# A change to a kernel

A Trainium2 kernel in raw Bass. Each change is traced through the code before it is run; then its result is given, and at the end why.

## The inputs

The reference program's inputs, by name, type and shape:

~~~text
x: float32 [1250, 512]
src: int32 [20000]
dst: int32 [20000]
edge_weight: float32 [20000]
L0_gnn_W1: float32 [512, 512]
L0_gnn_b1: float32 [512]
L0_gnn_W2: float32 [512, 512]
L0_gnn_b2: float32 [512]
L0_gnn_W_ih: float32 [1536, 512]
L0_gnn_W_hh: float32 [1536, 512]
L0_gnn_b_ih: float32 [1536]
L0_gnn_b_hh: float32 [1536]
L0_gnn_W_fc: float32 [512, 512]
L0_gnn_b_fc: float32 [512]
L1_gnn_W1: float32 [512, 512]
L1_gnn_b1: float32 [512]
L1_gnn_gamma: float32 [512]
L1_gnn_beta: float32 [512]
L1_gnn_W2: float32 [512, 512]
L1_gnn_b2: float32 [512]
L2_gnn_gate_W: float32 [512, 4]
L2_gnn_gate_b: float32 [4]
L2_gnn_Wl: float32 [4, 2, 512, 512]
L2_gnn_bl: float32 [4, 2, 512]
L2_gnn_Wr: float32 [4, 2, 512, 512]
L3_gnn_W: float32 [512, 512]
~~~

## The kernel

This version passes the check below. Parts that the changes do not touch are left out, as marked.

~~~python
from contextlib import ExitStack
import concourse.bass as bass
from concourse import mybir
ACT = mybir.ActivationFunctionType
ALU = mybir.AluOpType
AX = mybir.AxisListType
F32 = mybir.dt.float32
F16 = mybir.dt.float16
BF16 = mybir.dt.bfloat16
I32 = mybir.dt.int32
N, D, E = 1250, 512, 20000
P = 128
NP, NT = 125, 10
KT = D // P
EP, ET = 125, 160
EH = ET // 2
WD = 25
NW = N // WD
NCH = [(0, 417), (417, 834), (834, 1250)]
NE = 4
LN_EPS = 1e-5
HS = 4096.0
ROUND = 1.5 * 2.0 ** 24
XS, MS = 2.0 ** 10, 2.0 ** 15
L2_STEPS = 24
WSLOT = KT * D
def layout(nc, io):
    ctx = ExitStack()
    with ctx:
        def sb(name, shape, dt=F32):
            return ctx.enter_context(nc.sbuf_tensor(name, shape, dt))
        def sem(name):
            return ctx.enter_context(nc.semaphore(name))
        adj = sb("adj", [P, NT * N])
        big = sb("big", [P, (N + 1) * 12])
# ... lines 36 to 39 left out
        ws = sb("ws", [P, 2 * WSLOT])
        psum = ctx.enter_context(nc.psum_tensor("psum", [P, 8, 512], F32))
        adj_v = adj[:].rearrange("p (t n) -> p t n", n=N)
        wt_v = big[:, 0:NT * N].rearrange("p (t n) -> p t n", n=N)
# ... lines 44 to 46 left out
        invdeg_row = big[:, tail + N:tail + 2 * N]
# ... lines 48 to 50 left out
        fc_bias = r2_f[:, 4400:4400 + D]
        def weight(ap):
            return ap.rearrange("p (k n) -> p k n", k=KT)
        def wslot(i):
            return weight(ws[:, i * WSLOT:(i + 1) * WSLOT])
# ... lines 56 to 59 left out
        agg_x = [a.bitcast(F16).rearrange("p (a n) -> p a n", a=2) for a in
                 (big[:, tail:tail + N], big[:, tail + N:tail + 2 * N], adj[:, at:at + N], adj[:, at + N:at + 2 * N])]
        l2_bias = adj[:, at + 2 * N:at + 2 * N + D]
        at += 2 * N + D
        l2_tmp = [adj[0:NP, at + i * D:at + (i + 1) * D] for i in range(2)]
        layer1_f32 = [adj[:, at + i * D:at + (i + 1) * D] for i in range(2)]
        l2w16 = [adj[:, i * WSLOT:(i + 1) * WSLOT].bitcast(F16).rearrange("p (a k n) -> p a k n", a=2, k=KT) for i in range(4)]
        mean16 = big[:, 0:NT * N].bitcast(F16).rearrange("p (t a n) -> p t a n", t=NT, a=2)
        rows16 = hn_f.bitcast(F16).rearrange("p (t a n) -> p t a n", t=NT, a=2)
        r1_16 = r1[:].rearrange("p k n -> p (k n)").bitcast(F16).rearrange("p (a k n) -> p a k n", a=2, k=KT)
        r2_16 = r2_f.bitcast(F16).rearrange("p (a k n) -> p a k n", a=2, k=KT)
        mean_f32 = ws[0:NP, 0:N]
        iota16 = r2_f[:, 0:625].bitcast(F16)
        src_hot = r2_f[:, 625:625 * 3].bitcast(BF16).rearrange("p (h n) -> p h n", h=2)
        dst_hot = r2_f[:, 3125:3225].bitcast(BF16).rearrange("p (h n) -> p h n", h=2)
# ... lines 75 to 91 left out
        ones = sb("ones", [P, P])
        bounds = sb("bounds", [1, 4, NW], I32)
        inv_col = sb("inv_col", [P, NT])
        bcol = sb("bcol_sb", [P, 56])
        b1c, b2c, bihc, bhhc = bcol[:, 0:4], bcol[:, 4:8], bcol[:, 8:20], bcol[:, 20:32]
        gamc, betc, blc = bcol[:, 32:36], bcol[:, 36:40], bcol[:, 40:56]
        gate_w = sb("gate_w", [P, KT, NE])
# ... lines 99 to 118 left out
        minus_half = sb("minus_half", [P, 1])
        ebias = sb("ebias", [P, KT])
        warm = sb("warm", [P, 1])
        top = sb("top", [P, 6])
        esc = sb("esc", [P, 8])
        d_cnt = nc.dram_tensor("edge_counts", [NT, NP, N], F32, kind="Internal").ap()
        d_wt = nc.dram_tensor("edge_weights", [NT, NP, N], F32, kind="Internal").ap()
        d_adj = nc.dram_tensor("adj_rows", [NT, NP, N], F32, kind="Internal").ap()
        d_invdeg = nc.dram_tensor("invdeg", [NP, N], F32, kind="Internal").ap()
        sems = {}
        def s(name):
            if name not in sems:
                sems[name] = sem(name)
            return sems[name]
        block = ctx.enter_context(nc.Block())
        def w_rows(dst_ap, src):
            return dst_ap, src.rearrange("(k p) n -> p k n", p=P)
        def tiles(ap):
            return ap.rearrange("t p n -> p t n")
        @block.sync
        def _(sp):
# ... lines 140 to 154 left out
            sp.wait_ge(s("win_weights"), NW + 2)
            sp.dma_start(tiles(d_wt), wt_v[0:NP]).then_inc(s("wt_out"), 16)
            sp.wait_ge(s("invdeg_ready"), 1)
            sp.dma_start(d_invdeg, invdeg_row[0:NP]).then_inc(s("invdeg_out"), 16)
            sp.wait_ge(s("tr_stored"), 3 * NT)
            sp.dma_start(tiles(d_adj), wt_v[0:NP]).then_inc(s("adj_out"), 16)
            sp.wait_ge(s("h2_done"), NT)
            for g, place in enumerate((weight(whh[0]), weight(whh[1]), wslot(1))):
# ... lines 163 to 176 left out
            for c in range(2):
                sp.wait_ge(s(f"gru_put{c}"), N + 1)
            sp.dma_start(l1_bias, io["l1_b1"].partition_broadcast(P)).then_inc(s("l1b1_in"), 16)
            sp.dma_start(invdeg_row[0:NP], d_invdeg).then_inc(s("invdeg_in"), 16)
            sp.wait_ge(s("cnt_out0"), 16)
            sp.wait_ge(s("cnt_out1"), 16)
            sp.dma_start(wt_v[0:NP], tiles(d_cnt)).then_inc(s("cnt_in"), 16)
            sp.wait_ge(s("l1h1_stored"), NT)
            sp.dma_start(l1_bias, io["l1_b2"].partition_broadcast(P)).then_inc(s("l1b2_in"), 16)
            def l2_weights(e, layer):
                for m, name in enumerate((f"Wl{layer}", f"Wr{layer}")):
                    sp.dma_start(wslot(m), io[name][bass.ds(e, 1)].rearrange("e (k p) n -> p (e k) n", p=P)).then_inc(s(f"ew{layer}_in"), 16)
            sp.wait_ge(s("l1h2_done"), NT)
            sp.wait_ge(s("mean_ready"), NT)
            l2_weights(0, 0)
            with sp.Fori(0, NE) as e:
                sp.wait_ge(s("ew0_split"), e + 1)
                l2_weights(e, 1)
                sp.wait_ge(s("eout_stored"), e * NT)
                sp.dma_start(l2_bias, io["bl1"][bass.ds(e, 1)].rearrange("e d -> (e d)").partition_broadcast(P)).then_inc(s("eb_in"), 16)
                sp.wait_ge(s("ew1_split"), e + 1)
                l2_weights(sp.snap((e + 1) % NE), 0)
            sp.wait_ge(s("ew0_split"), NE + 1)
            sp.dma_start(*w_rows(wslot(0), io["l3_W"])).then_inc(s("l3w_in"), 16)
            sp.wait_ge(s("eadd"), NE * NT)
            sp.wait_ge(s("wt_out"), 16)
            sp.dma_start(adj_v[0:NP], tiles(d_wt)).then_inc(s("wt_in"), 16)
# ... lines 204 to 208 left out
        def _(pool):
# ... lines 210 to 212 left out
            pool.memset(minus_half[:], -0.5).then_inc(s("const"), 1)
            pool.memset(big[:, N * 12:], 0.0).then_inc(s("const"), 1)
            pool.wait_ge(s("ident0"), 1)
            pool.affine_select(out=ident[:], in_=ident[:], compare_op=ALU.not_equal, fill=1.0, base=0,
# ... lines 217 to 223 left out
            with pool.Fori(0, NW // 2) as i:
                for u in range(2):
# ... lines 226 to 231 left out
                    pool.wait_ge(s("parts_sum"), w + 1)
                    pool.tensor_copy(wt_v[0:NP, :, bass.ds(w * WD, WD)], c[:, :, 0:WD]).then_inc(s("win_weights"), 1)
            pool.wait_ge(s("deg1_col"), 1)
            pool.tensor_tensor(inv_col[0:NP], inv_col[0:NP], minus_half[0:NP, 0:1].to_broadcast([NP, NT]), ALU.pow).then_inc(s("inv_col_ready"), 1)
            pool.wait_ge(s("top_part"), 1)
            pool.partition_all_reduce(wmax[:, 7:8], wmax[:, 6:7], P, bass.bass_isa.ReduceOp.max).then_inc(s("top_all"), 1)
            for c in range(2):
                pool.sem_inc(s(f"gru_kept{c}"), 2)
            with pool.Fori(0, N // 2) as i:
                for u in range(2):
                    t = 2 * i + u
                    for c in range(2):
                        pool.wait_ge(s(f"gru_upd{c}"), t + 1)
                        pool.tensor_copy(r1[:, 2 * c:2 * c + 2, bass.ds(t, 1)], upd[:, 1 - u, c, 2:14:7]).then_inc(s(f"gru_kept{c}"), 1)
            def roots(n0, n1):
                for n in range(n0, n1):
                    p = slice(0, P) if NT <= n < NT + KT else slice(0, NP)
                    pool.wait_ge(s("var"), n + 1)
                    pool.tensor_tensor(mv[p, 2:3], mv[p, 2:3], minus_half[p, 0:1], ALU.pow).then_inc(s("root"), 1)
            roots(0, 2 * NT + KT)
            pool.wait_ge(s("top_part"), 2)
            pool.partition_all_reduce(top[:, 4:5], top[:, 5:6], P, bass.bass_isa.ReduceOp.max).then_inc(s("top_all"), 1)
            for n in range(2 * NE + 1):
                pool.wait_ge(s("top_part"), n + 3)
                pool.partition_all_reduce(top[:, 3:4], top[:, 2:3], P, bass.bass_isa.ReduceOp.max).then_inc(s("top_all"), 1)
            roots(2 * NT + KT, 4 * NT + KT)
        @block.tensor
        def _(pe):
            mm = nc.tensor.matmul
            def out_rows(i, bank0, done, stored, base=0):
                if i >= 4:
                    pe.wait_ge(s(stored), base + i - 3)
                return psum[:, bank0 + i % 4]
            def rows_product(name, bank0, cols, w, base=0, before=None):
                for t in range(NT):
                    if before:
                        before(t)
                    o = out_rows(t, bank0, None, f"{name}_stored", base)
                    for k in range(KT):
                        m = mm(o[0:NP], cols[:, k, t * NP:(t + 1) * NP], w[:, k], start=(k == 0), stop=(k == KT - 1))
                    m.then_inc(s(f"{name}_done"), 1)
            def agg_cols(name, bank0, rows, mat):
                i = 0
                for f in range(KT):
                    for n0, n1 in NCH:
                        o = out_rows(i, bank0, None, f"{name}_stored")
                        for t in range(NT):
                            m = mm(o[:, 0:n1 - n0], rows[0:NP, t, f * P:(f + 1) * P], mat[0:NP, t, n0:n1],
                                   start=(t == 0), stop=(t == NT - 1))
                        m.then_inc(s(f"{name}_done"), 1)
                        i += 1
            def turn(name, t, bank0):
                pe.wait_ge(s(f"{name}_ln"), t + 1)
                if t >= 4:
                    pe.wait_ge(s(f"{name}_turned"), t - 3)
                for k in range(KT):
                    m = nc.tensor.transpose(psum[:, bank0 + t % 4, k * NP:(k + 1) * NP], xr[0:NP, t, k * P:(k + 1) * P], ident[0:NP, 0:NP])
                m.then_inc(s(f"{name}_turn"), 1)
# ... lines 290 to 336 left out
            def inv_everywhere(h1_tile):
                if h1_tile == 2:
                    pe.wait_ge(s("inv_col_ready"), 1)
                    for t in range(NT):
                        m = mm(psum[:, 4 + t // 4, (t % 4) * NP:(t % 4 + 1) * NP], inv_col[0:NP, t:t + 1].to_broadcast([NP, P]), ident[0:NP, 0:NP],
                               start=True, stop=True, skip_group_check=True)
                    m.then_inc(s("inv_rows"), 1)
# ... lines 344 to 375 left out
            def gru_gate(u, c, kc, g, pieces=every):
                for j, k in pieces:
                    at = (4 if g == 2 else 3) * j
                    for part in range(2):
                        m = mm(psum[:, 4 * c + g, at:at + 2], whh16[g][:, part, 2 * kc + k, (2 * c + j) * P:(2 * c + j + 1) * P],
                               h16[:, u, kc, k], start=(kc == 0 and j == 0 and k == 0 and part == 0),
                               stop=(kc == 1 and k == 1 and part == 1), skip_group_check=True)
                return m
# ... lines 384 to 432 left out
            m.then_inc(s("logits"), 1)
            def mm_parts(o, a, b, start, stop):
                for i, (pa, pb) in enumerate(((0, 0), (0, 1), (1, 0))):
                    m = mm(o, a(pa), b(pb), start=start and i == 0, stop=stop and i == 2)
                return m
            pe.wait_ge(s("mean_ready"), NT)
            pe.wait_ge(s("x_split"), NT)
            i = 0
            for f in range(KT):
                for n0, n1 in NCH:
                    o = out_rows(i, 4, None, "aggx_stored")
                    for t in range(NT):
                        m = mm_parts(o[:, 0:n1 - n0], lambda a: rows16[0:NP, t, a, f * P:(f + 1) * P], lambda a: mean16[0:NP, t, a, n0:n1],
                                     t == 0, t == NT - 1)
                    m.then_inc(s("aggx_done"), 1)
                    i += 1
            pe.wait_ge(s("aggx_stored"), 12)
            pe.wait_ge(s("x_split"), NT + KT)
            pe.wait_ge(s("gates_read"), 1)
            with pe.Fori(0, NE // 2) as ei:
                for u in range(2):
                    e = 2 * ei + u
                    b0, b1 = (0, 4) if u == 0 else (4, 0)
                    pe.wait_ge(s("ew0_split"), e + 1)
                    i = 0
# ... lines 458 to 466 left out
                    pe.wait_ge(s("ew1_split"), e + 1)
                    pe.wait_ge(s("eout_stored"), e * NT)
                    for t in range(NT):
                        o = out_rows(t, b1, None, "u_stored", e * NT)
                        for k in range(KT):
                            m = mm_parts(o[0:NP], lambda a: r1_16[:, a, k, t * NP:(t + 1) * NP], lambda a: l2w16[2][:, a, k], k == 0, k == KT - 1)
                        m.then_inc(s("u_done"), 1)
                    for d in range(NT):
                        o = out_rows(d, b0, None, "eout_stored", e * NT)
                        for k in range(KT):
                            mm_parts(o[0:NP], lambda a: r1_16[:, a, k, d * NP:(d + 1) * NP], lambda a: l2w16[3][:, a, k], k == 0, False)
                        if d == 0:
                            pe.wait_ge(s("u_stored"), e * NT + NT)
                        for t in range(NT):
                            m = mm_parts(o[0:NP], lambda a: mean16[0:NP, t, a, d * NP:(d + 1) * NP], lambda a: rows16[0:NP, t, a], False, t == NT - 1)
                        m.then_inc(s("eout_done"), 1)
            for t in range(NT):
                turn("l2", t, 0)
# ... lines 485 to 495 left out
        def _(act):
# ... lines 497 to 509 left out
            def take_rows(name, bank0, base=0):
                for t in range(NT):
                    act.wait_ge(s(f"{name}_done"), base + t + 1)
                    nc.scalar.copy(hn[0:NP, t], psum[0:NP, bank0 + t % 4]).then_inc(s(f"{name}_stored"), 1)
            def take_turned(name, bank0, to=r2):
                for t in range(NT):
                    act.wait_ge(s(f"{name}_turn"), t + 1)
                    nc.scalar.copy(to[:, :, t * NP:(t + 1) * NP], psum[:, bank0 + t % 4, 0:4 * NP].rearrange("p (k n) -> p k n", k=KT)).then_inc(s(f"{name}_turned"), 1)
            act.wait_ge(s("const"), 9)
            nc.scalar.copy(warm[:], ident[:, 0:1]).then_inc(s("warm"), 1)
            act.sem_inc(s("win_read"), 2)
            with act.Fori(0, NW // 2) as i:
                for u in range(2):
                    w = 2 * i + u
                    acc = psum[0:NP, 2 * u:2 * u + 2, 0:500].rearrange("p b (t c) -> p b t c", c=100)
                    act.wait_ge(s("win_done"), w + 1)
                    nc.scalar.copy(adj_v[0:NP, :, bass.ds(w * WD, WD)].rearrange("p (b t) c -> p b t c", b=2), acc[:, :, :, 0:WD]).then_inc(s("win_counts"), 1)
                    act.wait_ge(s("win_weights"), w + 1)
                    nc.scalar.copy(cparts[u][0:NP].rearrange("p (b t) c -> p b t c", b=2), acc[:, :, :, WD:4 * WD]).then_inc(s("parts_ready"), 1)
                    act.wait_ge(s("parts_ready"), w + 1)
                    act.sem_inc(s("win_read"), 1)
# ... lines 531 to 539 left out
            def put(t, c, g):
                columns = psum[:, 4 * c + 2, 3:8:4] if g == 2 else psum[:, 4 * c + g, 2:6:3]
                return nc.scalar.copy(columns, big[:, bass.ds(t * 12 + c * 6 + 2 * g, 2)])
# ... lines 543 to 549 left out
                    def gate_r(c):
                        act.wait_ge(s(f"gru_r_sum{c}"), t + 1)
                        nc.scalar.activation(mul_n[:, c, 3:8:4], sum_rz[:, c, 0, 2:6:3], ACT.Sigmoid).then_inc(s(f"gru_r{c}"), 1)
                    def gate_z(c):
                        act.wait_ge(s(f"gru_z_sum{c}"), t + 1)
                        nc.scalar.activation(upd_mul[:, c, 2:14:7], sum_rz[:, c, 1, 2:6:3], ACT.Sigmoid).then_inc(s(f"gru_z{c}"), 1)
                    def gate_n(c):
                        act.wait_ge(s(f"gru_n_sum{c}"), t + 1)
                        nc.scalar.activation(upd_add[:, c, 0:14:7], sum_n[:, c, 3:8:4], ACT.Tanh).then_inc(s(f"gru_n{c}"), 1)
# ... lines 559 to 572 left out
            for f in range(KT):
                act.wait_ge(s("bn_ready"), f + 1)
                nc.scalar.activation(r1[:, f], r1[:, f], ACT.Relu, scale=bnc[:, 0, f:f + 1], bias=bnc[:, 1, f:f + 1]).then_inc(s("l1norm"), 1)
            take_turned("l1out", 4, r1)
            act.wait_ge(s("l1out_done"), NT)
            for t in range(NT):
                act.wait_ge(s("l1out_ln"), t + 1)
                nc.scalar.activation(rows16[0:NP, t, 0], xr[0:NP, t], ACT.Copy, scale=XS).then_inc(s("x_hi"), 1)
            act.wait_ge(s("l1out_turned"), NT)
            for k in range(KT):
                nc.scalar.activation(r2_16[:, 0, k], r1[:, k], ACT.Copy, scale=XS).then_inc(s("x_hi"), 1)
            act.wait_ge(s("gate_in"), 1)
            nc.scalar.activation(gates[0:NP], gates[0:NP], ACT.Exp).then_inc(s("gate_exp"), 1)
            act.wait_ge(s("mean_ready"), NT)
            i = 0
            for f in range(KT):
                for n0, n1 in NCH:
                    act.wait_ge(s("aggx_done"), i + 1)
                    nc.scalar.activation(agg_x[f][:, 0, n0:n1], psum[:, 4 + i % 4, 0:n1 - n0], ACT.Copy, scale=1.0 / MS).then_inc(s("part_hi"), 1)
                    i += 1
            act.wait_ge(s("x_split"), NT + KT)
            with act.Fori(0, NE // 2) as ei:
                for u in range(2):
                    e = 2 * ei + u
                    b0, b1 = (0, 4) if u == 0 else (4, 0)
                    act.wait_ge(s("ew0_split"), e + 1)
                    nc.scalar.copy(ebias[:], blc[:, bass.ds(e * KT, KT)]).then_inc(s("ebias"), 1)
                    act.wait_ge(s("ebias"), 2 * e + 1)
                    nc.scalar.activation(ebias[:], ebias[:], ACT.Copy, scale=esc[:, 1:2]).then_inc(s("ebias"), 1)
                    act.wait_ge(s("ebias"), 2 * e + 2)
                    act.wait_ge(s("eadd"), e * NT)
                    i = 0
                    for f in range(KT):
                        for n0, n1 in NCH:
# ... lines 607 to 609 left out
                            for to in (layer1_f32[i % 2][:, 0:n1 - n0], r1_16[:, 0, f, n0:n1]):
                                m = nc.scalar.activation(to, psum[:, b0 + i % 4, 0:n1 - n0], ACT.Relu, scale=esc[:, 3:4], bias=ebias[:, f:f + 1])
                            m.then_inc(s("layer1_stored"), 1)
                            i += 1
                    for t in range(NT):
                        act.wait_ge(s("u_done"), e * NT + t + 1)
                        nc.scalar.activation(rows16[0:NP, t, 0], psum[0:NP, b1 + t % 4], ACT.Copy, scale=1.0 / MS).then_inc(s("part_hi"), 1)
            take_turned("l2", 0)
            take_rows("z", 4)
        @block.vector
        def _(dve):
            v = nc.vector
            linked, roots = [0], [0]
            def link(ins):
                linked[0] += 1
                ins.then_inc(s("dve_link"), 1)
                dve.wait_ge(s("dve_link"), linked[0])
            def ln_rows(t, name):
                x = xr[0:NP, t]
                link(v.bn_stats(stat[0:NP, 0], x))
                link(v.bn_aggr(mv[0:NP, 0:2], stat[0:NP, 0]))
                roots[0] += 1
                v.tensor_scalar(mv[0:NP, 2:3], mv[0:NP, 1:2], LN_EPS, None, ALU.add).then_inc(s("var"), 1)
                dve.wait_ge(s("root"), roots[0])
                v.tensor_scalar(x, x, mv[0:NP, 0:1], mv[0:NP, 2:3], ALU.subtract, ALU.mult).then_inc(s(name), 1)
            dve.wait_ge(s("edges_in"), 48)
            link(v.tensor_copy(e_stage[0:EH, 0:2], e_int[0:EH]))
# ... lines 637 to 697 left out
            for c, (n0, n1) in enumerate(NCH):
                dve.wait_ge(s("deg"), c + 1)
                v.tensor_scalar(inv_row[:, n0:n1], psum[:, 4 + c, 0:n1 - n0], 1.0, None, ALU.add).then_inc(s("deg1"), 1)
                link(v.tensor_scalar(invdeg_row[:, n0:n1], psum[:, 4 + c, 0:n1 - n0], 1.0, None, ALU.max))
            dve.wait_ge(s("deg1_turn"), 1)
            v.tensor_copy(inv_col[0:NP], psum[0:NP, 7, 0:NT]).then_inc(s("deg1_col"), 1)
            link(v.reciprocal(invdeg_row, invdeg_row))
            dve.sem_inc(s("invdeg_ready"), 1)
            dve.wait_ge(s("inv_rows"), 1)
            for b in range(3):
                n0, n1 = 4 * NP * b, min(4 * NP * (b + 1), N)
# ... lines 709 to 716 left out
            for d in range(NT):
                for q in range(3):
                    n = 3 * d + q
                    dve.wait_ge(s("tr_done"), n + 1)
                    width = min(4, NT - 4 * q) * NP
                    v.tensor_copy(wt_v[0:NP, d, 4 * q * NP:4 * q * NP + width], psum[0:NP, n % 4, 0:width]).then_inc(s("tr_stored"), 1)
            dve.wait_ge(s("whh_in"), 48)
            for g, place in enumerate((whh[0], whh[1], ws[:, WSLOT:2 * WSLOT])):
# ... lines 725 to 729 left out
            dve.sem_inc(s("top_part"), 1)
            dve.wait_ge(s("top_all"), 1)
            link(v.tensor_scalar(wmax[:, 7:8], wmax[:, 7:8], 2.0 ** -60, None, ALU.max))
            bits = wmax[:, 7:8].bitcast(I32)
# ... lines 734 to 740 left out
            def split(g, source):
                flat = whh[g].bitcast(F16)
                hi, lo = flat[:, 0:WSLOT], flat[:, WSLOT:2 * WSLOT]
                sc = scw[:, 1:2] if g == 1 else scw[:, 0:1]
                link(v.tensor_scalar(hi, source, sc, None, ALU.mult))
                link(v.scalar_tensor_tensor(out=lo, in0=source, scalar=sc, in1=hi, op0=ALU.mult, op1=ALU.subtract))
                dve.sem_inc(s("whh_split"), 1)
# ... lines 748 to 756 left out
            dve.wait_ge(s("adj_out"), 16)
            dve.wait_ge(s("invdeg_out"), 16)
            i = 0
            for g in range(3):
# ... lines 761 to 792 left out
            signs_v = signs[:].rearrange("p (j a) -> p j a", a=2)
            def sevens(ap):
                return ap.rearrange("p (j a) -> p j a", a=7)
            def scan_rz(t, c, g):
                dve.wait_ge(s(f"gru_{'rz'[g]}_mm{c}"), t + 1)
                v.tensor_tensor_scan(sum_rz[:, c, g], mul_rz[:], psum[:, 4 * c + g, 0:6], 0.0, ALU.mult, ALU.add).then_inc(s(f"gru_{'rz'[g]}_sum{c}"), 1)
            def scan_n(t, c):
                dve.wait_ge(s(f"gru_n_mm{c}"), t + 1)
                dve.wait_ge(s(f"gru_r{c}"), t + 1)
                v.tensor_tensor_scan(sum_n[:, c], mul_n[:, c], psum[:, 4 * c + 2, 0:8], 0.0, ALU.mult, ALU.add).then_inc(s(f"gru_n_sum{c}"), 1)
            def update(t, u, c):
                dve.wait_ge(s(f"gru_kept{c}"), t + 1)
                dve.wait_ge(s(f"gru_fresh{c}"), t + 1)
                for gate in "zn" if c == 0 else "nz":
                    dve.wait_ge(s(f"gru_{gate}{c}"), t + 1)
                v.tensor_tensor_scan(upd[:, 1 - u, c], upd_mul[:, c], upd_add[:, c], 0.0, ALU.mult, ALU.add).then_inc(s(f"gru_upd{c}"), 1)
            def parts(t, u, c):
                dve.wait_ge(s(f"gru_upd{c}"), t + 1)
                new = sevens(upd[:, 1 - u, c])
                v.tensor_tensor(h16[:, 1 - u, c], new[:, :, 3:6:2], new[:, :, 5:7], ALU.subtract).then_inc(s(f"gru_state{c}"), 1)
                v.tensor_tensor(sevens(upd_add[:, c])[:, :, 1:3], new[:, :, 2:3].broadcast_to([P, 2, 2]), signs_v, ALU.mult).then_inc(s(f"gru_fresh{c}"), 1)
            with dve.Fori(0, N // 2) as i:
# ... lines 815 to 835 left out
            dve.wait_ge(s("cnt_in"), 16)
            dve.wait_ge(s("invdeg_in"), 16)
            for t in range(NT):
                link(v.scalar_tensor_tensor(out=mean_f32, in0=wt_v[0:NP, t], scalar=MS, in1=invdeg_row[0:NP], op0=ALU.mult, op1=ALU.mult))
                link(v.tensor_copy(mean16[0:NP, t, 0], mean_f32))
                v.tensor_tensor(mean16[0:NP, t, 1], mean_f32, mean16[0:NP, t, 0], ALU.subtract).then_inc(s("mean_ready"), 1)
                dve.wait_ge(s("mean_ready"), t + 1)
            for f in range(KT):
                for c, (n0, n1) in enumerate(NCH):
                    dve.wait_ge(s("l1agg_stored"), 3 * f + c + 1)
                    link(v.bn_stats(stat[:, c], r1[:, f, n0:n1]))
# ... lines 847 to 860 left out
                v.tensor_tensor(xr[0:NP, t], psum[0:NP, t % 4], xr[0:NP, t], ALU.add).then_inc(s("l1out_stored"), 1)
                dve.wait_ge(s("l1out_stored"), t + 1)
                ln_rows(t, "l1out_ln")
            for t in range(NT):
                dve.wait_ge(s("x_hi"), t + 1)
                v.scalar_tensor_tensor(out=rows16[0:NP, t, 1], in0=xr[0:NP, t], scalar=XS, in1=rows16[0:NP, t, 0], op0=ALU.mult, op1=ALU.subtract).then_inc(s("x_split"), 1)
            expert, steps = [None], [0]
            def step(ins):
                if expert[0] is None:
                    link(ins)
                else:
                    steps[0] += 1
                    ins.then_inc(s("l2_link"), 1)
                    dve.wait_ge(s("l2_link"), expert[0] * L2_STEPS + steps[0])
            def power(to, of, shift):
                step(v.tensor_scalar(to.bitcast(I32), of.bitcast(I32), 0x7F800000, None, ALU.bitwise_and))
                step(v.tensor_scalar(to.bitcast(I32), to.bitcast(I32), -1.0, (shift + 2 * 127) * one, ALU.mult, ALU.add))
            def largest(layer, n_in, part):
                if part == 0:
                    dve.wait_ge(s(f"ew{layer}_in"), n_in)
                    step(v.tensor_reduce(top[:, 0:1], ws[:], AX.X, ALU.max))
                else:
                    step(v.tensor_reduce(top[:, 1:2], ws[:], AX.X, ALU.min))
                    step(v.tensor_scalar(top[:, 1:2], top[:, 1:2], -1.0, None, ALU.mult))
                    v.tensor_tensor(top[:, 2:3], top[:, 0:1], top[:, 1:2], ALU.max).then_inc(s("top_part"), 1)
            def scales(layer, n_all):
                dve.wait_ge(s("top_all"), n_all)
                step(v.tensor_scalar(top[:, 3:4], top[:, 3:4], 2.0 ** -60, None, ALU.max))
                if layer == 0:
                    step(v.tensor_scalar(top[:, 5:6], top[:, 3:4], 2.0 * D, top[:, 4:5], ALU.mult, ALU.add))
                    power(esc[:, 0:1], top[:, 3:4], 13)
                    power(esc[:, 1:2], top[:, 5:6], 10)
                    step(v.tensor_scalar(esc[:, 5:6].bitcast(I32), esc[:, 0:1].bitcast(I32), -1.0, 2 * 127 * one, ALU.mult, ALU.add))
                    step(v.scalar_tensor_tensor(out=esc[:, 3:4], in0=esc[:, 5:6], scalar=1.0 / XS, in1=esc[:, 1:2], op0=ALU.mult, op1=ALU.mult))
                else:
                    power(esc[:, 2:3], top[:, 3:4], 9)
                    for a, b in ((5, 1), (6, 2)):
                        step(v.tensor_scalar(esc[:, a:a + 1].bitcast(I32), esc[:, b:b + 1].bitcast(I32), -1.0, 2 * 127 * one, ALU.mult, ALU.add))
                    step(v.tensor_tensor(esc[:, 4:5], esc[:, 5:6], esc[:, 6:7], ALU.mult))
            def split_weight(layer, m):
                to = l2w16[2 * layer + m]
                scale = esc[:, 2 * layer:2 * layer + 1]
                step(v.tensor_scalar(to[:, 0], wslot(m), scale, None, ALU.mult))
                last = v.scalar_tensor_tensor(out=to[:, 1], in0=wslot(m), scalar=scale, in1=to[:, 0], op0=ALU.mult, op1=ALU.subtract)
                if m == 1:
                    last.then_inc(s(f"ew{layer}_split"), 1)
            link(v.tensor_reduce(top[:, 0:1], blc, AX.X, ALU.max))
            link(v.tensor_reduce(top[:, 1:2], blc, AX.X, ALU.min))
            link(v.tensor_scalar(top[:, 1:2], top[:, 1:2], -1.0, None, ALU.mult))
            v.tensor_tensor(top[:, 5:6], top[:, 0:1], top[:, 1:2], ALU.max).then_inc(s("top_part"), 1)
            dve.wait_ge(s("top_all"), 2)
            for part in range(2):
                largest(0, 32, part)
            dve.wait_ge(s("logits"), 1)
# ... lines 915 to 931 left out
            for k in range(KT):
                dve.wait_ge(s("x_hi"), NT + k + 1)
                v.scalar_tensor_tensor(out=r2_16[:, 1, k], in0=r1[:, k], scalar=XS, in1=r2_16[:, 0, k], op0=ALU.mult, op1=ALU.subtract).then_inc(s("x_split"), 1)
            scales(0, 3)
            i = 0
            for f in range(KT):
                for n0, n1 in NCH:
                    dve.wait_ge(s("part_hi"), i + 1)
                    v.scalar_tensor_tensor(out=agg_x[f][:, 1, n0:n1], in0=psum[:, 4 + i % 4, 0:n1 - n0], scalar=1.0 / MS,
                                           in1=agg_x[f][:, 0, n0:n1], op0=ALU.mult, op1=ALU.subtract).then_inc(s("aggx_stored"), 1)
                    if i in (2, 5):
                        split_weight(0, i // 3)
                    i += 1
            with dve.Fori(0, NE // 2) as ei:
                for u in range(2):
                    e = 2 * ei + u
# ... lines 948 to 950 left out
                    for f in range(KT):
                        for n0, n1 in NCH:
                            dve.wait_ge(s("layer1_stored"), e * 12 + i + 1)
                            v.tensor_tensor(r1_16[:, 1, f, n0:n1], layer1_f32[i % 2][:, 0:n1 - n0], r1_16[:, 0, f, n0:n1], ALU.subtract).then_inc(s("layer1_split"), 1)
                            if i in (4, 5):
                                largest(1, e * 32 + 32, i - 4)
                            if i == 7:
                                scales(1, 2 * e + 4)
                            if i in (8, 10):
                                split_weight(1, i // 2 - 4)
                            i += 1
                    for t in range(NT):
                        dve.wait_ge(s("part_hi"), 12 + e * NT + t + 1)
                        v.scalar_tensor_tensor(out=rows16[0:NP, t, 1], in0=psum[0:NP, b1 + t % 4], scalar=1.0 / MS, in1=rows16[0:NP, t, 0],
                                               op0=ALU.mult, op1=ALU.subtract).then_inc(s("u_stored"), 1)
                    dve.wait_ge(s("eb_in"), e * 16 + 16)
                    for t in range(NT):
                        tmp = l2_tmp[t % 2]
                        dve.wait_ge(s("eout_done"), e * NT + t + 1)
                        v.scalar_tensor_tensor(out=tmp, in0=psum[0:NP, b0 + t % 4], scalar=esc[0:NP, 4:5], in1=l2_bias[0:NP], op0=ALU.mult, op1=ALU.add).then_inc(s("eout_stored"), 1)
                        dve.wait_ge(s("eout_stored"), e * NT + t + 1)
                        v.tensor_scalar(tmp, tmp, 0.0, gsel[0:NP, bass.ds(e, 1), t:t + 1].rearrange("p a t -> p (a t)"), ALU.max, ALU.mult).then_inc(s("eweighted"), 1)
                        dve.wait_ge(s("eweighted"), e * NT + t + 1)
                        v.tensor_tensor(xr[0:NP, t], xr[0:NP, t], tmp, ALU.add).then_inc(s("eadd"), 1)
                        if t in (2, 3):
                            largest(0, e * 32 + 64, t - 2)
                        if t == 5:
                            scales(0, 2 * e + 5)
                        if t in (6, 7):
                            split_weight(0, t - 6)
                    assert steps[0] == L2_STEPS
            dve.wait_ge(s("eadd"), NE * NT)
            for t in range(NT):
                ln_rows(t, "l2_ln")
            dve.wait_ge(s("l2_ln"), NT)
            for t in range(NT):
                dve.wait_ge(s("l3_done"), t + 1)
                v.scalar_tensor_tensor(out=xr[0:NP, t], in0=psum[0:NP, t % 4], scalar=0.0, in1=xr[0:NP, t], op0=ALU.max, op1=ALU.add).then_inc(s("l3_stored"), 1)
                dve.wait_ge(s("l3_stored"), t + 1)
                ln_rows(t, "final_ln")
def kernel(**inputs):
# ... lines 992 to 995 left out
    def cols(x):
        return x.reshape(-1, P).T
# ... lines 998 to 1010 left out
    io = {k[3:]: nc.dram_tensor(k, x.shape, mybir.dt.from_np(x.dtype), kind="ExternalInput").ap() for k, x in arrays.items()}
    io["out"] = nc.dram_tensor("out", (N, D), F32, kind="ExternalOutput").ap()
# ... lines 1013 to 1016 left out
~~~

## The check

Each version is built for the chip and then run in the instruction-level simulator with its race detector on. The run must end, and the outputs must be finite and agree with the reference within bounds. A version can fail by a data race, a semaphore race, a deadlock, NaN or inf, wrong values, a read of memory that it has not written, or a refusal by the build. The simulator fills memory that was never written with NaN and refuses most reads of bytes that still belong to an earlier tile.

## Change 1, to the kernel above

~~~diff
--- before.py
+++ after.py
@@ -21,8 +21,10 @@
 LN_EPS = 1e-5
 HS = 4096.0
 ROUND = 1.5 * 2.0 ** 24
-XS, MS = 2.0 ** 10, 2.0 ** 15
-L2_STEPS = 24
+XS = 2.0 ** 10
+US = 2.0 ** -15
+EXACT = 2048.0
+L2_STEPS = 35
 WSLOT = KT * D
 def layout(nc, io):
     ctx = ExitStack()
@@ -64,11 +66,12 @@
         l2_tmp = [adj[0:NP, at + i * D:at + (i + 1) * D] for i in range(2)]
         layer1_f32 = [adj[:, at + i * D:at + (i + 1) * D] for i in range(2)]
         l2w16 = [adj[:, i * WSLOT:(i + 1) * WSLOT].bitcast(F16).rearrange("p (a k n) -> p a k n", a=2, k=KT) for i in range(4)]
-        mean16 = big[:, 0:NT * N].bitcast(F16).rearrange("p (t a n) -> p t a n", t=NT, a=2)
+        cnt16 = big[:, 0:NT * N].bitcast(F16).rearrange("p (t a n) -> p t a n", t=NT, a=2)
         rows16 = hn_f.bitcast(F16).rearrange("p (t a n) -> p t a n", t=NT, a=2)
         r1_16 = r1[:].rearrange("p k n -> p (k n)").bitcast(F16).rearrange("p (a k n) -> p a k n", a=2, k=KT)
         r2_16 = r2_f.bitcast(F16).rearrange("p (a k n) -> p a k n", a=2, k=KT)
-        mean_f32 = ws[0:NP, 0:N]
+        cnt_f32 = ws[0:NP, 0:N]
+        invdeg_l2 = adj[:, 2 * WSLOT:2 * WSLOT + N]
         iota16 = r2_f[:, 0:625].bitcast(F16)
         src_hot = r2_f[:, 625:625 * 3].bitcast(BF16).rearrange("p (h n) -> p h n", h=2)
         dst_hot = r2_f[:, 3125:3225].bitcast(BF16).rearrange("p (h n) -> p h n", h=2)
@@ -92,6 +95,7 @@
         ones = sb("ones", [P, P])
         bounds = sb("bounds", [1, 4, NW], I32)
         inv_col = sb("inv_col", [P, NT])
+        invdeg_col = sb("invdeg_col", [P, NT])
         bcol = sb("bcol_sb", [P, 56])
         b1c, b2c, bihc, bhhc = bcol[:, 0:4], bcol[:, 4:8], bcol[:, 8:20], bcol[:, 20:32]
         gamc, betc, blc = bcol[:, 32:36], bcol[:, 36:40], bcol[:, 40:56]
@@ -119,12 +123,16 @@
         minus_half = sb("minus_half", [P, 1])
         ebias = sb("ebias", [P, KT])
         warm = sb("warm", [P, 1])
+        agg_scale = sb("agg_scale", [P, NT])
+        cnt_max = sb("cnt_max", [P, NT])
+        cnt_top = sb("cnt_top", [P, 2])
+        has_lo = sb("has_lo", [1, 1], I32)
         top = sb("top", [P, 6])
         esc = sb("esc", [P, 8])
         d_cnt = nc.dram_tensor("edge_counts", [NT, NP, N], F32, kind="Internal").ap()
         d_wt = nc.dram_tensor("edge_weights", [NT, NP, N], F32, kind="Internal").ap()
         d_adj = nc.dram_tensor("adj_rows", [NT, NP, N], F32, kind="Internal").ap()
-        d_invdeg = nc.dram_tensor("invdeg", [NP, N], F32, kind="Internal").ap()
+        d_invdeg = nc.dram_tensor("invdeg", [P, N], F32, kind="Internal").ap()
         sems = {}
         def s(name):
             if name not in sems:
@@ -155,7 +163,7 @@
             sp.wait_ge(s("win_weights"), NW + 2)
             sp.dma_start(tiles(d_wt), wt_v[0:NP]).then_inc(s("wt_out"), 16)
             sp.wait_ge(s("invdeg_ready"), 1)
-            sp.dma_start(d_invdeg, invdeg_row[0:NP]).then_inc(s("invdeg_out"), 16)
+            sp.dma_start(d_invdeg, invdeg_row).then_inc(s("invdeg_out"), 16)
             sp.wait_ge(s("tr_stored"), 3 * NT)
             sp.dma_start(tiles(d_adj), wt_v[0:NP]).then_inc(s("adj_out"), 16)
             sp.wait_ge(s("h2_done"), NT)
@@ -177,7 +185,7 @@
             for c in range(2):
                 sp.wait_ge(s(f"gru_put{c}"), N + 1)
             sp.dma_start(l1_bias, io["l1_b1"].partition_broadcast(P)).then_inc(s("l1b1_in"), 16)
-            sp.dma_start(invdeg_row[0:NP], d_invdeg).then_inc(s("invdeg_in"), 16)
+            sp.dma_start(invdeg_row, d_invdeg).then_inc(s("invdeg_in"), 16)
             sp.wait_ge(s("cnt_out0"), 16)
             sp.wait_ge(s("cnt_out1"), 16)
             sp.dma_start(wt_v[0:NP], tiles(d_cnt)).then_inc(s("cnt_in"), 16)
@@ -187,7 +195,7 @@
                 for m, name in enumerate((f"Wl{layer}", f"Wr{layer}")):
                     sp.dma_start(wslot(m), io[name][bass.ds(e, 1)].rearrange("e (k p) n -> p (e k) n", p=P)).then_inc(s(f"ew{layer}_in"), 16)
             sp.wait_ge(s("l1h2_done"), NT)
-            sp.wait_ge(s("mean_ready"), NT)
+            sp.wait_ge(s("cnt_ready"), NT)
             l2_weights(0, 0)
             with sp.Fori(0, NE) as e:
                 sp.wait_ge(s("ew0_split"), e + 1)
@@ -250,9 +258,11 @@
                     pool.tensor_tensor(mv[p, 2:3], mv[p, 2:3], minus_half[p, 0:1], ALU.pow).then_inc(s("root"), 1)
             roots(0, 2 * NT + KT)
             pool.wait_ge(s("top_part"), 2)
+            pool.partition_all_reduce(cnt_top[:, 1:2], cnt_top[:, 0:1], P, bass.bass_isa.ReduceOp.max).then_inc(s("top_all"), 1)
+            pool.wait_ge(s("top_part"), 3)
             pool.partition_all_reduce(top[:, 4:5], top[:, 5:6], P, bass.bass_isa.ReduceOp.max).then_inc(s("top_all"), 1)
             for n in range(2 * NE + 1):
-                pool.wait_ge(s("top_part"), n + 3)
+                pool.wait_ge(s("top_part"), n + 4)
                 pool.partition_all_reduce(top[:, 3:4], top[:, 2:3], P, bass.bass_isa.ReduceOp.max).then_inc(s("top_all"), 1)
             roots(2 * NT + KT, 4 * NT + KT)
         @block.tensor
@@ -435,19 +445,30 @@
                 for i, (pa, pb) in enumerate(((0, 0), (0, 1), (1, 0))):
                     m = mm(o, a(pa), b(pb), start=start and i == 0, stop=stop and i == 2)
                 return m
-            pe.wait_ge(s("mean_ready"), NT)
+            pe.wait_ge(s("cnt_ready"), NT)
             pe.wait_ge(s("x_split"), NT)
+            lo_runs = pe.value_load(has_lo[0:1, 0:1], min_val=0, max_val=1)
+            def mm_counts(o, counts_left, counts, rows, start):
+                def tile(t, c, start, stop):
+                    for a in range(2):
+                        left, right = (counts(t, c), rows(t, a)) if counts_left else (rows(t, a), counts(t, c))
+                        m = mm(o, left, right, start=start and a == 0, stop=stop and a == 1)
+                    return m
+                for t in range(NT - 1):
+                    tile(t, 0, start and t == 0, False)
+                with pe.Fori(0, lo_runs):
+                    for t in range(NT):
+                        tile(t, 1, False, False)
+                return tile(NT - 1, 0, False, True)
             i = 0
             for f in range(KT):
                 for n0, n1 in NCH:
                     o = out_rows(i, 4, None, "aggx_stored")
-                    for t in range(NT):
-                        m = mm_parts(o[:, 0:n1 - n0], lambda a: rows16[0:NP, t, a, f * P:(f + 1) * P], lambda a: mean16[0:NP, t, a, n0:n1],
-                                     t == 0, t == NT - 1)
+                    m = mm_counts(o[:, 0:n1 - n0], False, lambda t, c: cnt16[0:NP, t, c, n0:n1], lambda t, a: rows16[0:NP, t, a, f * P:(f + 1) * P], True)
                     m.then_inc(s("aggx_done"), 1)
                     i += 1
             pe.wait_ge(s("aggx_stored"), 12)
-            pe.wait_ge(s("x_split"), NT + KT)
+            pe.wait_ge(s("x_split"), NT + KT + 1)
             pe.wait_ge(s("gates_read"), 1)
             with pe.Fori(0, NE // 2) as ei:
                 for u in range(2):
@@ -472,13 +493,14 @@
                             m = mm_parts(o[0:NP], lambda a: r1_16[:, a, k, t * NP:(t + 1) * NP], lambda a: l2w16[2][:, a, k], k == 0, k == KT - 1)
                         m.then_inc(s("u_done"), 1)
                     for d in range(NT):
-                        o = out_rows(d, b0, None, "eout_stored", e * NT)
+                        if d >= 2:
+                            pe.wait_ge(s("eout_stored"), e * NT + d - 1)
+                        b = b0 + 2 * (d % 2)
                         for k in range(KT):
-                            mm_parts(o[0:NP], lambda a: r1_16[:, a, k, d * NP:(d + 1) * NP], lambda a: l2w16[3][:, a, k], k == 0, False)
+                            mm_parts(psum[0:NP, b], lambda a: r1_16[:, a, k, d * NP:(d + 1) * NP], lambda a: l2w16[3][:, a, k], k == 0, k == KT - 1)
                         if d == 0:
                             pe.wait_ge(s("u_stored"), e * NT + NT)
-                        for t in range(NT):
-                            m = mm_parts(o[0:NP], lambda a: mean16[0:NP, t, a, d * NP:(d + 1) * NP], lambda a: rows16[0:NP, t, a], False, t == NT - 1)
+                        m = mm_counts(psum[0:NP, b + 1], True, lambda t, c: cnt16[0:NP, t, c, d * NP:(d + 1) * NP], lambda t, a: rows16[0:NP, t, a], True)
                         m.then_inc(s("eout_done"), 1)
             for t in range(NT):
                 turn("l2", t, 0)
@@ -583,12 +605,11 @@
                 nc.scalar.activation(r2_16[:, 0, k], r1[:, k], ACT.Copy, scale=XS).then_inc(s("x_hi"), 1)
             act.wait_ge(s("gate_in"), 1)
             nc.scalar.activation(gates[0:NP], gates[0:NP], ACT.Exp).then_inc(s("gate_exp"), 1)
-            act.wait_ge(s("mean_ready"), NT)
             i = 0
             for f in range(KT):
                 for n0, n1 in NCH:
-                    act.wait_ge(s("aggx_done"), i + 1)
-                    nc.scalar.activation(agg_x[f][:, 0, n0:n1], psum[:, 4 + i % 4, 0:n1 - n0], ACT.Copy, scale=1.0 / MS).then_inc(s("part_hi"), 1)
+                    act.wait_ge(s("aggx_stored"), i + 1)
+                    nc.scalar.copy(agg_x[f][:, 0, n0:n1], layer1_f32[i % 2][:, 0:n1 - n0]).then_inc(s("part_hi"), 1)
                     i += 1
             act.wait_ge(s("x_split"), NT + KT)
             with act.Fori(0, NE // 2) as ei:
@@ -613,7 +634,12 @@
                             i += 1
                     for t in range(NT):
                         act.wait_ge(s("u_done"), e * NT + t + 1)
-                        nc.scalar.activation(rows16[0:NP, t, 0], psum[0:NP, b1 + t % 4], ACT.Copy, scale=1.0 / MS).then_inc(s("part_hi"), 1)
+                        nc.scalar.activation(rows16[0:NP, t, 0], psum[0:NP, b1 + t % 4], ACT.Copy, scale=US).then_inc(s("part_hi"), 1)
+                    for t in range(NT):
+                        act.wait_ge(s("eout_done"), e * NT + t + 1)
+                        if t >= 2:
+                            act.wait_ge(s("eadd"), e * NT + t - 1)
+                        nc.scalar.activation(l2_tmp[t % 2], psum[0:NP, b0 + 2 * (t % 2) + 1], ACT.Copy, scale=agg_scale[0:NP, t:t + 1]).then_inc(s("part_hi"), 1)
             take_turned("l2", 0)
             take_rows("z", 4)
         @block.vector
@@ -700,8 +726,10 @@
                 v.tensor_scalar(inv_row[:, n0:n1], psum[:, 4 + c, 0:n1 - n0], 1.0, None, ALU.add).then_inc(s("deg1"), 1)
                 link(v.tensor_scalar(invdeg_row[:, n0:n1], psum[:, 4 + c, 0:n1 - n0], 1.0, None, ALU.max))
             dve.wait_ge(s("deg1_turn"), 1)
+            link(v.tensor_scalar(invdeg_col[0:NP], psum[0:NP, 7, 0:NT], -1.0, 1.0, ALU.add, ALU.max))
             v.tensor_copy(inv_col[0:NP], psum[0:NP, 7, 0:NT]).then_inc(s("deg1_col"), 1)
             link(v.reciprocal(invdeg_row, invdeg_row))
+            link(v.reciprocal(invdeg_col[0:NP], invdeg_col[0:NP]))
             dve.sem_inc(s("invdeg_ready"), 1)
             dve.wait_ge(s("inv_rows"), 1)
             for b in range(3):
@@ -836,10 +864,13 @@
             dve.wait_ge(s("cnt_in"), 16)
             dve.wait_ge(s("invdeg_in"), 16)
             for t in range(NT):
-                link(v.scalar_tensor_tensor(out=mean_f32, in0=wt_v[0:NP, t], scalar=MS, in1=invdeg_row[0:NP], op0=ALU.mult, op1=ALU.mult))
-                link(v.tensor_copy(mean16[0:NP, t, 0], mean_f32))
-                v.tensor_tensor(mean16[0:NP, t, 1], mean_f32, mean16[0:NP, t, 0], ALU.subtract).then_inc(s("mean_ready"), 1)
-                dve.wait_ge(s("mean_ready"), t + 1)
+                link(v.tensor_reduce(cnt_max[0:NP, t:t + 1], wt_v[0:NP, t], AX.X, ALU.max))
+                link(v.tensor_copy(cnt_f32, wt_v[0:NP, t]))
+                link(v.tensor_copy(cnt16[0:NP, t, 0], cnt_f32))
+                v.tensor_tensor(cnt16[0:NP, t, 1], cnt_f32, cnt16[0:NP, t, 0], ALU.subtract).then_inc(s("cnt_ready"), 1)
+                dve.wait_ge(s("cnt_ready"), t + 1)
+            link(v.memset(cnt_top[:, 0:1], 0.0))
+            v.tensor_reduce(cnt_top[0:NP, 0:1], cnt_max[0:NP], AX.X, ALU.max).then_inc(s("top_part"), 1)
             for f in range(KT):
                 for c, (n0, n1) in enumerate(NCH):
                     dve.wait_ge(s("l1agg_stored"), 3 * f + c + 1)
@@ -861,6 +892,10 @@
                 v.tensor_tensor(xr[0:NP, t], psum[0:NP, t % 4], xr[0:NP, t], ALU.add).then_inc(s("l1out_stored"), 1)
                 dve.wait_ge(s("l1out_stored"), t + 1)
                 ln_rows(t, "l1out_ln")
+            dve.wait_ge(s("top_all"), 2)
+            link(v.tensor_scalar(cnt_top[0:1, 1:2], cnt_top[0:1, 1:2], EXACT, None, ALU.is_gt))
+            link(v.tensor_copy(has_lo[:], cnt_top[0:1, 1:2]))
+            link(v.tensor_copy(invdeg_l2, invdeg_row))
             for t in range(NT):
                 dve.wait_ge(s("x_hi"), t + 1)
                 v.scalar_tensor_tensor(out=rows16[0:NP, t, 1], in0=xr[0:NP, t], scalar=XS, in1=rows16[0:NP, t, 0], op0=ALU.mult, op1=ALU.subtract).then_inc(s("x_split"), 1)
@@ -897,6 +932,7 @@
                     for a, b in ((5, 1), (6, 2)):
                         step(v.tensor_scalar(esc[:, a:a + 1].bitcast(I32), esc[:, b:b + 1].bitcast(I32), -1.0, 2 * 127 * one, ALU.mult, ALU.add))
                     step(v.tensor_tensor(esc[:, 4:5], esc[:, 5:6], esc[:, 6:7], ALU.mult))
+                    step(v.tensor_scalar(agg_scale[0:NP], invdeg_col[0:NP], esc[0:NP, 4:5], 1.0 / US, ALU.mult, ALU.mult))
             def split_weight(layer, m):
                 to = l2w16[2 * layer + m]
                 scale = esc[:, 2 * layer:2 * layer + 1]
@@ -908,7 +944,7 @@
             link(v.tensor_reduce(top[:, 1:2], blc, AX.X, ALU.min))
             link(v.tensor_scalar(top[:, 1:2], top[:, 1:2], -1.0, None, ALU.mult))
             v.tensor_tensor(top[:, 5:6], top[:, 0:1], top[:, 1:2], ALU.max).then_inc(s("top_part"), 1)
-            dve.wait_ge(s("top_all"), 2)
+            dve.wait_ge(s("top_all"), 3)
             for part in range(2):
                 largest(0, 32, part)
             dve.wait_ge(s("logits"), 1)
@@ -932,16 +968,21 @@
             for k in range(KT):
                 dve.wait_ge(s("x_hi"), NT + k + 1)
                 v.scalar_tensor_tensor(out=r2_16[:, 1, k], in0=r1[:, k], scalar=XS, in1=r2_16[:, 0, k], op0=ALU.mult, op1=ALU.subtract).then_inc(s("x_split"), 1)
-            scales(0, 3)
-            i = 0
-            for f in range(KT):
-                for n0, n1 in NCH:
-                    dve.wait_ge(s("part_hi"), i + 1)
-                    v.scalar_tensor_tensor(out=agg_x[f][:, 1, n0:n1], in0=psum[:, 4 + i % 4, 0:n1 - n0], scalar=1.0 / MS,
-                                           in1=agg_x[f][:, 0, n0:n1], op0=ALU.mult, op1=ALU.subtract).then_inc(s("aggx_stored"), 1)
-                    if i in (2, 5):
-                        split_weight(0, i // 3)
-                    i += 1
+            scales(0, 4)
+            def lower(i):
+                f, (n0, n1) = i // 3, NCH[i % 3]
+                dve.wait_ge(s("part_hi"), i + 1)
+                link(v.tensor_tensor(agg_x[f][:, 1, n0:n1], layer1_f32[i % 2][:, 0:n1 - n0], agg_x[f][:, 0, n0:n1], ALU.subtract))
+            for i in range(12):
+                n0, n1 = NCH[i % 3]
+                dve.wait_ge(s("aggx_done"), i + 1)
+                v.tensor_tensor(layer1_f32[i % 2][:, 0:n1 - n0], psum[:, 4 + i % 4, 0:n1 - n0], invdeg_l2[:, n0:n1], ALU.mult).then_inc(s("aggx_stored"), 1)
+                if i >= 1:
+                    lower(i - 1)
+                if i in (2, 5):
+                    split_weight(0, i // 3)
+            lower(11)
+            dve.sem_inc(s("x_split"), 1)
             with dve.Fori(0, NE // 2) as ei:
                 for u in range(2):
                     e = 2 * ei + u
@@ -955,27 +996,29 @@
                             if i in (4, 5):
                                 largest(1, e * 32 + 32, i - 4)
                             if i == 7:
-                                scales(1, 2 * e + 4)
+                                scales(1, 2 * e + 5)
                             if i in (8, 10):
                                 split_weight(1, i // 2 - 4)
                             i += 1
                     for t in range(NT):
-                        dve.wait_ge(s("part_hi"), 12 + e * NT + t + 1)
-                        v.scalar_tensor_tensor(out=rows16[0:NP, t, 1], in0=psum[0:NP, b1 + t % 4], scalar=1.0 / MS, in1=rows16[0:NP, t, 0],
+                        dve.wait_ge(s("part_hi"), 12 + e * 2 * NT + t + 1)
+                        v.scalar_tensor_tensor(out=rows16[0:NP, t, 1], in0=psum[0:NP, b1 + t % 4], scalar=US, in1=rows16[0:NP, t, 0],
                                                op0=ALU.mult, op1=ALU.subtract).then_inc(s("u_stored"), 1)
                     dve.wait_ge(s("eb_in"), e * 16 + 16)
                     for t in range(NT):
                         tmp = l2_tmp[t % 2]
                         dve.wait_ge(s("eout_done"), e * NT + t + 1)
-                        v.scalar_tensor_tensor(out=tmp, in0=psum[0:NP, b0 + t % 4], scalar=esc[0:NP, 4:5], in1=l2_bias[0:NP], op0=ALU.mult, op1=ALU.add).then_inc(s("eout_stored"), 1)
+                        dve.wait_ge(s("part_hi"), 12 + e * 2 * NT + NT + t + 1)
+                        v.scalar_tensor_tensor(out=tmp, in0=psum[0:NP, b0 + 2 * (t % 2)], scalar=esc[0:NP, 4:5], in1=tmp, op0=ALU.mult, op1=ALU.add).then_inc(s("eout_stored"), 1)
                         dve.wait_ge(s("eout_stored"), e * NT + t + 1)
+                        step(v.tensor_tensor(tmp, tmp, l2_bias[0:NP], ALU.add))
                         v.tensor_scalar(tmp, tmp, 0.0, gsel[0:NP, bass.ds(e, 1), t:t + 1].rearrange("p a t -> p (a t)"), ALU.max, ALU.mult).then_inc(s("eweighted"), 1)
                         dve.wait_ge(s("eweighted"), e * NT + t + 1)
                         v.tensor_tensor(xr[0:NP, t], xr[0:NP, t], tmp, ALU.add).then_inc(s("eadd"), 1)
                         if t in (2, 3):
                             largest(0, e * 32 + 64, t - 2)
                         if t == 5:
-                            scales(0, 2 * e + 5)
+                            scales(0, 2 * e + 6)
                         if t in (6, 7):
                             split_weight(0, t - 6)
                     assert steps[0] == L2_STEPS
~~~

### Trace

**Step 1. The diff, hunk by hunk.**
- Constants: `XS`, `US = 2^-15`, `EXACT = 2048`, `L2_STEPS` 24 to 35.
- Views: `cnt16` over `big[:, 0:NT*N]`, `cnt_f32` over `ws[0:NP, 0:N]`, `invdeg_l2` over `adj[:, 4096:5346]`.
- New tiles `invdeg_col`, `agg_scale`, `cnt_max`, `cnt_top`, `has_lo`; `d_invdeg` becomes [P, N], as do its two DMAs.
- SP waits `cnt_ready` for `mean_ready`.
- Pool: one more all-reduce, `top_part` thresholds up by one.
- PE: `mm_counts` with a runtime loop; `x_split` wait NT+KT+1; eout uses banks `b` and `b + 1` in pairs.
- ACT: aggx hi comes from `layer1_f32`; a new eout loop writes `l2_tmp` and increments `part_hi`.
- DVE: `invdeg_col`, counts, `has_lo`, `invdeg_l2`, `agg_scale`, `lower`, new `part_hi` thresholds, and a separate add of `l2_bias`.

**Step 2. Who writes the new operands?** `invdeg_row[:, n0:n1]` is written on all 128 partitions from `psum[:, 4 + c, ...]`, so the wider store and reload carry written bytes. `invdeg_col[0:NP]` comes from `psum[0:NP, 7, 0:NT]`, which holds degree+1; adding -1 and taking max with 1 gives the divisor, and a linked reciprocal follows. `cnt_top[:, 0:1]` is memset on 128 partitions under a link, then its first 125 are reduced, so the all-reduce reads only written bytes. `cnt_max` columns are each linked.

**Step 3. Do the `top_part` and `top_all` counts agree?** GRU gives 1, the counts 2, the gate bias 3, the first `largest(0)` 4. Pool waits 2, 3, then n+4 = 4..12. DVE waits `top_all` 2 before touching `cnt_top`, 3 after the bias, `scales(0, 4)`. For e=0, `scales(1, 5)` and `scales(0, 6)`; for e=3, 11 and 12, and Pool makes 3+9 = 12. Pool serves 24 roots before its wait at 2; those are NT, KT and NT normalisations, issued by DVE before its wait at 2. No cycle is visible here.

**Step 4. The runtime loop on PE.** `has_lo` is written under a link before the `x_split` increments, and PE loads it after `wait_ge(s("x_split"), NT)`. With small counts `has_lo` is 0. The group starts at `tile(0, 0)` with a=0 and stops at `tile(NT-1, 0)` with a=1; the loop lies between with both flags false. One start per bank and group follows the accumulation rule in the Trainium skill's PSUM page. Operand shapes: [125, 128] against [125, up to 417], and [125, 125] against [125, 512]; each output fits one bank.

**Step 5. aggx hand-off.** At i=0 DVE waits `aggx_done` 1, writes `layer1_f32[0]`, increments `aggx_stored` to 1. ACT copies and raises `part_hi` to 1. At i=1 DVE writes slot 1, then `lower(0)` waits `part_hi` 1. At i=2 slot 0 is rewritten: ACT's read ended with `part_hi` 1 and DVE's own read was linked. At i=11, `lower(10)`, then `lower(11)` waits 12 and the `sem_inc` brings `x_split` to 15, which PE waits. `invdeg_l2` occupies `adj` columns 4096..5345, while `split_weight(0, ...)` writes columns 0..4095; `l2w16[2]` is written only later, past `lower(11)`'s wait for `part_hi` 12, which follows the last read of `invdeg_l2`. `agg_x[1]` overlays `invdeg_row`, but ACT writes it after `aggx_stored` 4, past the linked copy. The start of `at` is left out, so its distance cannot be formed.

**Step 6. Step count.** Per expert: `largest` twice at 3 is 6, `scales(0)` 8, `scales(1)` 6+1 = 7, four `split_weight` steps, ten bias adds: 6+8+7+4+10 = 35. The assert holds.

**Step 7. Scale of the sums.** rows16 holds u·2^-15, the counts are integers, and `agg_scale` is invdeg·esc4·2^15. The dst index d·NP+p matches `invdeg_col[p, d]`. The aggx sum multiplied by `invdeg_l2` keeps the factor XS. The values are consistent.

**Step 8. eout banks and `part_hi`.** For e=0, d=0 uses banks 0 and 1, d=1 uses 2 and 3, d=2 waits `eout_stored` 1. That increment comes from DVE after it waited `part_hi` 12+0+10+0+1 = 23, so ACT's read of bank 1 has ended too. d=9 waits `eout_stored` 8, for t=7. For e=3, t=9 the threshold is 12+60+10+10 = 92, and ACT makes 12+80 = 92. ACT and DVE read different banks of a pair. `l2_tmp[t % 2]` is rewritten at t=2 after `eadd` 1, and at t=9 after `eadd` 8, both right. `agg_scale` reaches ACT through `ew1_split`, PE and `eout_done`; its next write follows DVE's waits on `part_hi`.

**Step 9. Who still guards `l2_bias`?** The old instruction read `in1=l2_bias[0:NP]` and itself carried `.then_inc(s("eout_stored"), 1)`. SP relies on it: `sp.wait_ge(s("eout_stored"), e * NT)` then `sp.dma_start(l2_bias, ...)`. Now the instruction with `eout_stored` has `in1=tmp`, and the bias is read afterwards by `step(v.tensor_tensor(tmp, tmp, l2_bias[0:NP], ALU.add))`.
Trip e=0, t=8: the read completes before t=9 increments `eout_stored`, so it is ordered. Trip t=9: `eout_stored` becomes 10, DVE waits for 10, then issues the add that reads `l2_bias`.
SP at e=1: `ew0_split` >= 2 was met at t=7 of expert 0, `l2_weights(1, 1)` only issues DMAs, then `eout_stored` >= 10 passes on that same increment and the DMA writes `l2_bias`. The add signals only `l2_link`, which SP never waits on; `eweighted` and `eadd` 10 are not waited on before this DMA either.
Could another wait close it? `ew1_split` of e=1 comes after the DMA in SP's order. None does. The same pair recurs at e=2 and e=3.

**Step 10. The other direction.** DVE waits `eb_in` e*16+16 before the t loop, so the new bias is read after landing; only the overwrite is unguarded. The time a DMA takes to start is not an ordering.

**Step 11. Weighing.** Counts, banks, scales and hand-offs close. The t=9 read of `l2_bias` in experts 0 to 2 against SP's DMA write for the next expert has no ordering path on any schedule. Values would probably come out right because the DMA is slow, but the race detector should report it. The forecast is a data race on `l2_bias`.

Verdict before the run: it fails with a data race (chance of passing: 5 in 100).

### Result

The version failed with a data race.

~~~text
RaceCondition: Single-core race (core 0)
WRITE(adj) without proper synchronization with prior op READ(adj) which is DVE instruction #16081, but this WRITE is only synchronized with DVE instructions through #16080. The current op is SDMA packets on HWDGE queue of SP (qSPDynamicHW) engines 0,1,2,3,4,5,6,7,8,9,10,11,12,13,14,15 (#39 on engine 0).
Prior Instruction I-7319 : DVE TensorTensor wait:S[eout_stored]>=R[DVE_tmp_7311] out=[dt.float32@adj_set+11716:[[12500, 125], [1, 512]]] in=[dt.float32@adj_set+11716:[[12500, 125], [1, 512]], dt.float32@adj_set+10692:[[12500, 125], [1, 512]]] op=AluOpType.add  update:S[l2_link]++1
Current Instruction I-123 :  SP DMACopy out=[dt.float32@adj_set+10692:[[12500, 128], [1, 512]], R64[SP_bcreg0_lo:SP_bcreg0_hi]] in=[dt.float32@in_bl1_set:R[SP_tmp_121][[0, 128], [1, 512]], R64[SP_bcreg0_lo:SP_bcreg0_hi]] queue=qSPDynamicHW mode=Copy oob_is_err=True cce_op=AluOpType.bypass single_packet=False ant_dge_precooked=True  update:S[eb_in]+=16
~~~

## Trying a fix

Step 9 found this. The READ, I-7319, adds `adj` column 10692, `l2_bias`, into 11716, `l2_tmp[1]`, and updates `l2_link`; the WRITE, I-123, is SP's `bl1` load. SP must wait for `eadd` instead, which follows that add's `l2_link` wait.

~~~diff
--- before.py
+++ after.py
@@ -201,5 +201,5 @@
                 sp.wait_ge(s("ew0_split"), e + 1)
                 l2_weights(e, 1)
-                sp.wait_ge(s("eout_stored"), e * NT)
+                sp.wait_ge(s("eadd"), e * NT)
                 sp.dma_start(l2_bias, io["bl1"][bass.ds(e, 1)].rearrange("e d -> (e d)").partition_broadcast(P)).then_inc(s("eb_in"), 16)
                 sp.wait_ge(s("ew1_split"), e + 1)
~~~

At `eadd` e*NT, all ten bias reads of the previous expert have completed. The next `eadd` increment needs this DMA through `eb_in`, so the wait races with none. No cycle arises: the weights for t=2 to 7 are requested earlier, and t=8 and 9 need nothing further from SP. The step count stays 35. The main risk is a second fault in later experts or the final layers, which the stopped run never reached. Chance of passing: 88 in 100.

The patched version passed the check.

The pass confirms that waiting for `eadd` orders the reload after every bias read, and that no second fault stood behind the race in this check; the patched version was not run on a chip. The text before the patch says "SP must wait for `eadd`", but `eweighted` also follows the bias add through the `l2_link` wait and would do. The patch cures the fault and gives up only the reload's overlap with the t=9 `eweighted` and `eadd` instructions.

## Why change 1 failed

The rule, from the Trainium skill's PSUM page and the code, is that an engine-attached increment signals completion of its own instruction, not of a later one. In the passing kernel the bias read and the `eout_stored` increment were one instruction, so its completion covered the read.

A chip could be harmed: the skill gives about 0.6 µs to an HWDGE DMA's first byte and 691 ns for a 512-element fp32 `tensor_tensor` add, so an overlap is possible (not run).

The trace in hindsight. The forecast before the run was right. Step 9 decided it: it asked which semaphore still covers the bias read and ran t=9 against SP's wait.

Recounted, these hold: 35 steps per expert, 12 `top_part` increments, `part_hi` 92 at e=3, t=9, and `x_split` 15.

Step 3 misnames the third `top_part` increment: it comes from `blc`, which ACT copies per expert into `ebias`, so it is the experts' first-layer bias and not a gate bias; its counts are right. Step 11's remark that values would probably come out right was a guess that no run tests. Step 5 left the start of `at` open; the message puts `l2_bias` at 10692, hence `at` was 8192 there, clear of `invdeg_l2`, which ends at 5345. The patched version leaves the code of steps 2 to 8 unchanged, and its pass agrees with them in the simulator.

To carry over. When an operand's read moves from the instruction that carries a semaphore increment to a later one, find every wait that used this increment to permit overwriting the operand, and run the last trip of the loop against it.
